# Row fetches by the sync and scalar DMA queues extended to the last, partial round of edge groups

A Trainium2 kernel in raw Bass, reviewed for correctness before it was run.

## The reference

~~~python
import numpy as np
import jax
import jax.numpy as jnp
def _softmax(x, axis=-1):
    return jax.nn.softmax(x, axis=axis)
def _gelu(x):
    return jax.nn.gelu(x, approximate=True)
def _silu(x):
    return jax.nn.silu(x)
def _sigmoid(x):
    return jax.nn.sigmoid(x)
def _layernorm(x, axis=-1, eps=1e-05):
    m = jnp.mean(x, axis=axis, keepdims=True)
    v = jnp.var(x, axis=axis, keepdims=True)
    return (x - m) / jnp.sqrt(v + eps)
def _scatter_add(tgt, idx, src, axis=0):
    return tgt.at[idx].add(src)
def _segment_sum(src, seg, n):
    return jax.ops.segment_sum(src, seg, n)
kernel_name = 'mk_gnn_preln_d1_gnn_r8_425aab'
def setup_inputs(seed: int=0):
    np.random.seed(seed)
    _w = jnp.asarray
    def _rec_inputs():
        import jax
        import jax.numpy as jnp
        _gk = jax.random.key(seed)
        x = -0.000202 + 1 * jax.random.normal(jax.random.fold_in(_gk, 1), (12500, 128), jnp.float32)
        _s = jax.random.randint(jax.random.fold_in(_gk, 2), (100000,), 0, 12500, jnp.int32)
        _d = jax.random.randint(jax.random.fold_in(_gk, 3), (100000,), 0, 12500, jnp.int32)
        _loop = jnp.arange(12500, dtype=jnp.int32)
        src = jnp.concatenate([_s, _d, _loop])
        dst = jnp.concatenate([_d, _s, _loop])
        _o = jnp.argsort(dst, stable=True)
        src = src[_o]
        dst = dst[_o]
        edge_attr_16 = 0.000254156 + 0.999948 * jax.random.normal(jax.random.fold_in(_gk, 11), (212500, 16), jnp.float32)
        return (x, src, dst, edge_attr_16)
    x, src, dst, edge_attr_16 = _rec_inputs()
    def _L0_gnn_setup():
        import jax, jax.numpy as jnp
        import numpy as np
        N, E = (6250, 100000)
        D, ED, L = (128, 16, 3)
        key = jax.random.key(seed)
        ks = jax.random.split(key, 16)
        inp = {'x': jax.random.normal(ks[0], (N, D), jnp.float32), 'edge_index': jax.random.randint(ks[1], (2, E), 0, N, jnp.int64), 'edge_attr': jax.random.normal(ks[2], (E, ED), jnp.float32), 'enc_w': jax.random.normal(ks[3], (D, D), jnp.float32) / np.sqrt(D), 'enc_b': jnp.zeros((D,), jnp.float32), 'edge_w': jax.random.normal(ks[4], (L, ED, D), jnp.float32) / np.sqrt(ED), 'edge_b': jnp.zeros((L, D), jnp.float32), 'mlp_w1': jax.random.normal(ks[5], (L, D, 2 * D), jnp.float32) / np.sqrt(D), 'mlp_b1': jnp.zeros((L, 2 * D), jnp.float32), 'mlp_w2': jax.random.normal(ks[6], (L, 2 * D, D), jnp.float32) / np.sqrt(2 * D), 'mlp_b2': jnp.zeros((L, D), jnp.float32), 'eps': jnp.zeros((L,), jnp.float32), 'out_w': jax.random.normal(ks[7], (D * (L + 1), D), jnp.float32) / np.sqrt(D * (L + 1)), 'out_b': jnp.zeros((D,), jnp.float32)}
        return inp
    _L0_gnn_all = _L0_gnn_setup()
    _L0_gnn_in = {k: v for k, v in _L0_gnn_all.items() if k in ('enc_w', 'enc_b', 'edge_w', 'edge_b', 'mlp_w1', 'mlp_b1', 'mlp_w2', 'mlp_b2', 'eps', 'out_w', 'out_b')}
    del _L0_gnn_all
    return {'x': x, 'src': src, 'dst': dst, 'edge_attr_16': edge_attr_16, 'L0_gnn_enc_w': _L0_gnn_in['enc_w'], 'L0_gnn_enc_b': _L0_gnn_in['enc_b'], 'L0_gnn_edge_w': _L0_gnn_in['edge_w'], 'L0_gnn_edge_b': _L0_gnn_in['edge_b'], 'L0_gnn_mlp_w1': _L0_gnn_in['mlp_w1'], 'L0_gnn_mlp_b1': _L0_gnn_in['mlp_b1'], 'L0_gnn_mlp_w2': _L0_gnn_in['mlp_w2'], 'L0_gnn_mlp_b2': _L0_gnn_in['mlp_b2'], 'L0_gnn_eps': _L0_gnn_in['eps'], 'L0_gnn_out_w': _L0_gnn_in['out_w'], 'L0_gnn_out_b': _L0_gnn_in['out_b']}
def reference(x, src, dst, edge_attr_16, L0_gnn_enc_w, L0_gnn_enc_b, L0_gnn_edge_w, L0_gnn_edge_b, L0_gnn_mlp_w1, L0_gnn_mlp_b1, L0_gnn_mlp_w2, L0_gnn_mlp_b2, L0_gnn_eps, L0_gnn_out_w, L0_gnn_out_b):
    import jax
    import jax.numpy as jnp
    def _L0_gnn_ref(x, edge_index, edge_attr, enc_w, enc_b, edge_w, edge_b, mlp_w1, mlp_b1, mlp_w2, mlp_b2, eps, out_w, out_b):
        import jax, jax.numpy as jnp
        import numpy as np
        N, E = (6250, 100000)
        D, ED, L = (128, 16, 3)
        src = edge_index[0]
        dst = edge_index[1]
        n_nodes = x.shape[0]
        n_layers = eps.shape[0]
        h = x @ enc_w + enc_b
        h_list = [h]
        for l in range(n_layers):
            e = edge_attr @ edge_w[l] + edge_b[l]
            msg = jax.nn.relu(h_list[l][src] + e)
            agg = jax.ops.segment_sum(msg, dst, num_segments=n_nodes)
            z = (1.0 + eps[l]) * h_list[l] + agg
            z = jax.nn.relu(z @ mlp_w1[l] + mlp_b1[l]) @ mlp_w2[l] + mlp_b2[l]
            h_list.append(jax.nn.relu(z))
        hcat = jnp.concatenate(h_list, axis=1)
        return hcat @ out_w + out_b
    edge_index = jnp.stack([src, dst])
    h = jnp.maximum(_layernorm(x, axis=-1), 0.0)
    x = x + _L0_gnn_ref(h, edge_index, edge_attr_16, L0_gnn_enc_w, L0_gnn_enc_b, L0_gnn_edge_w, L0_gnn_edge_b, L0_gnn_mlp_w1, L0_gnn_mlp_b1, L0_gnn_mlp_w2, L0_gnn_mlp_b2, L0_gnn_eps, L0_gnn_out_w, L0_gnn_out_b)
    return x
_drawn_inputs = setup_inputs
def setup_inputs(seed=0):
    import zlib
    import numpy as np
    out = dict(_drawn_inputs(seed))
    spreads = {'L0_gnn_enc_b': (0.0, 0.1),
     'L0_gnn_edge_b': (0.0, 0.1),
     'L0_gnn_mlp_b1': (0.0, 0.1),
     'L0_gnn_mlp_b2': (0.0, 0.1),
     'L0_gnn_eps': (0.0, 0.1),
     'L0_gnn_out_b': (0.0, 0.1)}
    factors = {}
    for name, (base, spread) in spreads.items():
        noise = np.random.default_rng([zlib.crc32(name.encode()), seed]).standard_normal(out[name].shape)
        drawn = base * np.exp(spread * noise) if base else spread * noise
        out[name] = jnp.asarray(drawn.astype(out[name].dtype))
    for name, factor in factors.items():
        out[name] = (out[name] * factor).astype(out[name].dtype)
    return out
~~~

## The kernel before

This version passed the check below.

Parts that the change does not touch are left out, as marked.

~~~python
import concourse.bass as bass
from concourse import mybir
from contextlib import ExitStack
import itertools
P = 128
D = 128
KE = 16
WIN = 64
TG = 4
EP = P
HALVES = ((0, 6), (6, 6))
HB = 6
RING = 12
SLOTS = 16
UT = 4
UC = UT * P
XP = 20
FIRST = 8
LAST = 2
NE_PS = 3
NA_PS = 2
NHOT = 4
ROW_GROUPS = (5, 11)
BY_SYNC = 68
CHUNKS = {"sync": (24, 24, 20), "act": (32, 28)}
S0 = 32
N0 = 4
def gnn_kernel(nc, x_t, src_t, src_g, dst_t, dst_g, ea_t, enc_w, enc_b, edge_w, edge_b, w1, b1, w2, b2,
               eps, out_w, out_b, out, edges, nodes):
    f32, i32, u8 = mybir.dt.float32, mybir.dt.int32, mybir.dt.uint8
    ALU, ACT, AX = mybir.AluOpType, mybir.ActivationFunctionType, mybir.AxisListType
    NT = x_t.shape[1] // D
    NP = NT * P
    NI = NT // UT
    ND = (-(-nodes // P) - LAST) // UT
    NU = ND + 1
    NR = ND * UT + LAST
    NTR = -(-edges // EP)
    NG = -(-NTR // TG)
    GL = NTR - (NG - 1) * TG
    NFULL = (NG - 1) // RING
    REST = NG - NFULL * RING
    NTE = src_t.shape[1]
    NGP = NTE // TG
    NB = NGP // RING * 2
    NBU = NFULL * 2 + sum(REST >= start + n for start, n in HALVES)
    L = w1.shape[0]
    HC = w1.shape[2] // D
    GR = 4
    KA = TG * KE + 1
    parts = [0, FIRST] + list(range(XP, NT + 1, XP))
    NPARTS = len(parts) - 1
    assert NT % XP == 0 and FIRST % UT == 0 and FIRST < XP and XP % UT == 0 and HC == 2 and NI > 8
    assert ND * UT + LAST == -(-nodes // P) and NGP == (NFULL + 1) * RING and NGP <= P * GR and NI <= NBU
    assert sum(CHUNKS["sync"]) == BY_SYNC and sum(CHUNKS["act"]) == EP - BY_SYNC
    assert HALVES[1][0] < REST and all(REST != group + 1 for group in ROW_GROUPS)
    h_table = [nc.dram_tensor(f"h_table{u}", (NR * P, D), f32).ap() for u in range(2)]
    h_units = [h[0:ND * UC, :].rearrange("(i p j) d -> p i (j d)", p=P, j=UT) for h in h_table]
    h_last = [h[ND * UC:NR * P, :].rearrange("(p j) d -> p (j d)", j=LAST) for h in h_table]
    h_bytes = [h.rearrange("n d -> (n d)").bitcast(u8) for h in h_table]
    spans_dram = nc.dram_tensor("spans", (2, NGP), i32).ap()
    ctx = ExitStack()
    with ctx:
        def sb(name, shape, dt=f32):
            return ctx.enter_context(nc.sbuf_tensor(name, shape, dt))
        def sem(name):
            return ctx.enter_context(nc.semaphore(name))
        def sems(name, n):
            return [sem(f"{name}{i}") for i in range(n)]
        out_acc = sb("out_acc", [P, NT, D])
        agg_t = sb("agg_t", [P, NP + WIN])
        rows = sb("rows", [P, SLOTS, TG, D])
        attr = [sb(f"attr{i}", [KA, HB * EP]) for i in range(2)]
        idx = sb("idx", [P, NTE], i32)
        far_idx = sb("far_idx", [P, TG], i32)
        far_attr = sb("far_attr", [KA, EP])
        row_at = sb("row_at", [2, (NFULL + 1) * EP], i32)
        onehot = sb("onehot", [P, NHOT, TG, WIN])
        dst_rel = sb("dst_rel", [P, NTE])
# ... lines 80 to 132 left out
        bank = [ctx.enter_context(nc.psum_tensor(f"bank{i}", [P, 512], f32)) for i in range(8)]
# ... lines 134 to 183 left out
        attr_in = sems("attr_in", 2)
        gathered = sems("gathered", RING)
        row_at_in = sem("row_at_in")
        fetched = sems("fetched", 2)
        e_done = sem("e_done")
        summed = sem("summed")
        relued = sem("relued")
        agg_done = sem("agg_done")
        added = sem("added")
        f_next, f_idx, f_attr, f_rows, f_got, f_e, f_hot, f_sum, f_msg, f_agg, f_add, f_shift, f_all = (
# ... lines 194 to 198 left out
        N_PAR = 6
        N_CONST = 10
        block = ctx.enter_context(nc.Block())
        def by_tile(cols, tiles):
            return cols.rearrange("d (p j) -> d j p", j=tiles)
        def take(eng, s, n):
            eng.wait_ge(s, n)
            eng.sem_clear(s)
# ... lines 207 to 209 left out
        def part_ahead(i):
            return (i + 7) // (XP // UT) + 1, (i + 7) % (XP // UT)
        def load_extra(eng):
            eng.wait_ge(s_ready, 1)
            return eng.value_load(extra[0:1, 0:1], min_val=0, max_val=NP // WIN + 1)
        def far_passes(eng, n, one_pass, after=None, before=None):
            with eng.If(n > 0):
                if before:
                    before()
                with eng.Fori(0, n):
                    one_pass()
                if after:
                    after()
        def load_unit(eng, hb):
            return eng.value_load(unit_at[0:1, bass.ds(hb, 1)], min_val=0, max_val=ND)
        def unit_before(unit):
            return nc.s_assert_within(unit - 1, 0, ND - 1, skip_runtime_bounds_check_because=(
                "the table holds 1 to ND or 0, and 0 is branched around"))
        def real_tiles(body, k):
            return GL if isinstance(body, int) and k == REST - 1 else TG
        def uses_of_slot(slot):
            return NFULL + (slot < REST)
        def uses_of_half(half):
            return NFULL + (REST > HALVES[half][0])
        def in_half(k):
            half = int(k >= HALVES[1][0])
            return half, k - HALVES[half][0]
        def load_left(eng):
            return eng.value_load(unit_at[0:1, NBU:NBU + 1], min_val=0, max_val=ND)
        def nodes_left(eng, first, node_body, before=None):
            with eng.If(first < ND):
                if before:
                    before()
                with eng.Fori(first, ND) as i:
                    node_body(i)
        def load_x(eng, part):
            t = slice(parts[part], parts[part + 1])
            eng.dma_start(out_acc[:, t, :], x_t[:, t.start * D:t.stop * D].rearrange("p (t d) -> p t d", d=D))\
               .then_inc(s_x[part], 16)
        def table_row(l, eng, at):
            byte = eng.snap(at, donate=True, min_val=0, max_val=(NR * P - 1) * (D * 4))
            return h_bytes[l % 2][bass.ds(byte, D * 4)].rearrange("(a d) -> a d", a=1)
        def fetch_rows(eng, l, b, u, first, chunks, named):
            for count in chunks:
                with ExitStack() as held:
                    at = [held.enter_context(eng.register(f"row_at{next(named)}")) for _ in range(count)]
                    eng.load(at, row_at[u:u + 1, bass.ds(b * EP + first, count)])
                    for i in range(count):
                        row = rows[first + i:first + i + 1, ROW_GROUPS[u], TG - 1, :]
                        eng.dma_start(row.bitcast(u8), table_row(l, eng, at[i])).then_inc(fetched[u], 16)
                first += count
        @block.sync
        def _(sp):
            for part in range(2):
                load_x(sp, part)
            for i in range(NI):
                sp.wait_ge(p_biased, i + 1)
                made = p_rows[i % 4].rearrange("p t d -> p (t d)")
                if i < ND:
                    sp.dma_start(h_units[0][:, i, :], made).then_inc(p_stored[i % 4], 16)
                else:
                    sp.dma_start(h_last[0], made[:, 0:LAST * D]).then_inc(p_stored[i % 4], 16)
                if i == 8:
                    sp.dma_start(dst_n, dst_g.rearrange("c (g e) -> c g e", g=GR)).then_inc(s_dst, 16)
                if i == 10:
                    sp.dma_start(dst_i, dst_t).then_inc(s_dst_t, 16)
                if i == 12:
                    sp.dma_start(idx[0:EP, :], src_t).then_inc(idx_in, 16)
                    for u, k in enumerate(ROW_GROUPS):
                        of_group = src_g.rearrange("(b t) e -> b t e", t=RING * TG)[:, k * TG + TG - 1, :]
                        sp.dma_start(row_at[u:u + 1, :].rearrange("a (b e) -> a b e", e=EP), of_group.unsqueeze(0))\
                          .then_inc(row_at_in, 16)
                if i == 14:
                    sp.dma_start(encb[:, :], enc_b).then_inc(s_par, 16)
                    sp.dma_start(b1s[:, :], b1).then_inc(s_par, 16)
                    sp.dma_start(b2s[:, :], b2).then_inc(s_par, 16)
                if i == 18:
                    sp.wait_ge(s_zeroed, 4)
                    for half, (start, n) in enumerate(HALVES):
                        sp.dma_start(attr[half][0:KA - 1, 0:n * EP], ea_t[:, start * EP:(start + n) * EP])\
                          .then_inc(attr_in[half], 16)
                if 0 <= i - (NI - TG - 2) < TG:
                    j = i - (NI - TG - 2)
                    cols = slice(j * D, (j + 1) * D)
                    sp.dma_start(edgew[j * KE:(j + 1) * KE, :, cols], edge_w.rearrange("l k n -> k l n"))\
                      .then_inc(s_edgew, 16)
                    sp.dma_start(edgew[KA - 1:KA, :, cols], edge_b.rearrange("(a l) n -> a l n", a=1))\
# ... lines 297 to 300 left out
                    sp.dma_start(outb[:, :], out_b.partition_broadcast(P)).then_inc(s_par, 16)
            named = itertools.count()
            for l in range(L):
                def far_pass():
                    with sp.Fori(0, NG) as g:
                        take(sp, f_next, 1)
                        sp.dma_start(far_idx[0:EP, :], src_t[:, bass.ds(g * TG, TG)]).then_inc(f_idx, 16)
                        sp.dma_start(far_attr[0:KA - 1, :], ea_t[:, bass.ds(g * EP, EP)]).then_inc(f_attr, 16)
                def fetch_body(b):
                    def freed(group):
                        before = l * NG + group + 1 + S0 - RING
                        if not isinstance(b, int):
                            wait_apart(sp, agg_done, b * RING + before)
                        elif b or l:
                            sp.wait_ge(agg_done, b * RING + before)
                    for u, group in enumerate(ROW_GROUPS):
                        freed(group)
                        fetch_rows(sp, l, b, u, 0, CHUNKS["sync"], named)
                if l == 0:
                    for u in range(4):
                        sp.wait_ge(p_stored[u], (NI + 3 - u) // 4 * 16)
                    sp.wait_ge(s_ready, 1)
                else:
                    sp.wait_ge(stored, l * NU * 16 + 16)
                fetch_body(0)
                with sp.Fori(1, NFULL) as b:
                    fetch_body(b)
                far_passes(sp, load_extra(sp), far_pass)
            sp.wait_ge(o_added, L * NU + N0)
            sp.dma_start(out[:, ND * UT * D:NR * D].rearrange("p (t d) -> p t d", d=D), out_acc[:, ND * UT:NR, :])\
              .then_inc(s_out, 16)
            sp.wait_ge(s_out, 16 * NU)
        @block.gpsimd
        def _(g):
            g.sem_inc(stored, 16)
            g.memset(ident[:, :], 0.0).then_inc(s_const, 1)
            g.iota(iota_i[:, :], pattern=[[1, WIN]], base=0, channel_multiplier=0).then_inc(s_const, 1)
            g.iota(ends_i[:, :], pattern=[[UC, ND]], base=UC, channel_multiplier=0).then_inc(s_const, 1)
            g.iota(block_i[:, :], pattern=[[1, NB]], base=0, channel_multiplier=0).then_inc(s_const, 1)
            g.memset(eps1[:, L:L + 1], 0.0).then_inc(s_const, 1)
            g.memset(lneps[:, :], 1e-5).then_inc(s_const, 1)
            g.memset(agg_t[:, NP:NP + WIN], 0.0).then_inc(s_const, 1)
            for i in range(2):
# ... lines 344 to 351 left out
            for i in range(NI):
                if i * UT in parts:
                    g.wait_ge(s_norm, parts.index(i * UT) + 1)
                if i >= 4:
                    g.wait_ge(p_turn, i - 3)
# ... lines 357 to 360 left out
                last.then_inc(p_norm_g, 1)
            def gather(l, dst, index):
                return g.indirect_dma_start(dst, None, h_table[l % 2], bass.IndirectOffsetOnAxis(ap=index, axis=0))
            for u in range(4):
                g.wait_ge(p_stored[u], (NI + 3 - u) // 4 * 16)
            for l in range(L):
                if l:
                    g.wait_ge(stored, l * NU * 16 + 16)
                def far_pass():
                    with g.Fori(0, NG):
                        take(g, f_idx, 16)
                        for j in range(TG):
                            gather(l, rows[0:EP, 0, j, :], far_idx[0:EP, j:j + 1]).then_inc(f_rows, 16)
                        g.wait_ge(f_rows, 16 * TG)
                        g.inc_swdge_sem([f_rows], [16 * TG], mode="sub")
                        g.sem_inc(f_got, 1)
                for group in range(NG):
                    slot = group % RING
                    if l == 0 and group == 0:
                        g.wait_ge(idx_in, 16)
                    if l == 0 and group == 8:
                        g.wait_ge(s_ready, 1)
                    if l or group >= RING:
                        g.wait_ge(agg_done, l * NG + group + 1 + S0 - RING)
                    tiles = min(TG, NTR - group * TG)
                    if slot in ROW_GROUPS and group < NFULL * RING:
                        tiles = TG - 1
                    elif tiles < TG:
                        g.inc_swdge_sem([gathered[slot]], [16 * (TG - tiles)], mode="add")
                    for t in range(group * TG, group * TG + tiles):
                        gather(l, rows[0:EP, slot, t % TG, :], idx[0:EP, t:t + 1]).then_inc(gathered[slot], 16)
                far_passes(g, load_extra(g), far_pass)
        @block.scalar
        def _(act):
            act.dma_start(encw[:, :], enc_w).then_inc(s_enc, 16)
            act.dma_start(encb_row, enc_b.rearrange("d a -> (a d)").partition_broadcast(P)).then_inc(s_enc, 16)
            for part in range(2, NPARTS):
                load_x(act, part)
            act.wait_ge(s_const, N_CONST)
            nc.scalar.activation(first_root[:, :], lneps[:, :], ACT.Sqrt, bias=lneps[:, 0:1])
            def roots(part):
# ... lines 402 to 405 left out
            def normalise(i):
                if i * UT in parts:
                    act.wait_ge(s_norm, parts.index(i * UT) + 1)
                if i >= 4:
                    act.wait_ge(p_turn, i - 3)
# ... lines 411 to 421 left out
            for i in range(NI):
                keep_turned(i)
                part, u = part_ahead(i)
                if part < NPARTS and u == 4:
                    roots(part)
                if i + 2 < NI:
                    normalise(i + 2)
            act.wait_ge(s_eps, 1)
            for i in range(NI):
# ... lines 431 to 444 left out
                nc.scalar.activation(hid[:, i % 2, :], enc_ps[i % 2][:, :], ACT.Identity, bias=encb[:, 0:1])\
                  .then_inc(h0_ready, 1)
                tiles = UT if i < ND else LAST
                real = slice(i * UC, i * UC + tiles * P)
                seed = dict(func=ACT.Identity, bias=encb1[:, 0:1], scale=eps1[:, 0:1])
# ... lines 450 to 455 left out
            def far_pass():
                with act.Fori(0, NG):
                    take(act, f_sum, 1)
                    nc.scalar.activation(rows[0:EP, 0, :, :], rows[0:EP, 0, :, :], ACT.Relu).then_inc(f_msg, 1)
            n_far = load_extra(act)
            for u in range(4):
# ... lines 462 to 467 left out
            for l in range(L):
# ... lines 469 to 473 left out
                def store(i):
                    n = i + l * NU
                    act.wait_ge(rows_ready, n + (1 + N0))
                    act.dma_start(h_units[(l + 1) % 2][:, bass.ds(i, 1), :],
                                  h_n[:, :, :].rearrange("p t d -> p (t d)").unsqueeze(1)).then_inc(stored, 16)
                def store_last():
                    act.wait_ge(rows_ready, ND + l * NU + (1 + N0))
                    act.dma_start(h_last[(l + 1) % 2], h_n[:, 0:LAST, :].rearrange("p t d -> p (t d)"))\
                       .then_inc(stored, 16)
                def load_attr(first, half, n):
                    act.dma_start(attr[half][0:KA - 1, 0:n * EP], ea_t[:, bass.ds(first * EP, n * EP)])\
                       .then_inc(attr_in[half], 16)
                def store_unit(b, half):
                    unit = load_unit(act, b * 2 + half)
                    with act.If(unit > 0):
                        (store if l < L - 1 else store_out)(unit_before(unit))
                act.wait_ge(stored, l * NU * 16 + 16)
                for u in range(2):
                    fetch_rows(act, l, 0, u, BY_SYNC, CHUNKS["act"], named)
                with act.Fori(0, NFULL - 1) as c:
                    for half, (start, n) in enumerate(HALVES):
                        wait_apart(act, e_done, c * RING + (l * NG + start + n + S0))
                        load_attr((c + 1) * RING + start, half, n)
                        store_unit(c, half)
                        wait_apart(act, agg_done, c * RING + (l * NG + ROW_GROUPS[half] + 1 + S0))
                        fetch_rows(act, l, c + 1, half, BY_SYNC, CHUNKS["act"], named)
                for half, (start, n) in enumerate(HALVES):
                    act.wait_ge(e_done, (NFULL - 1) * RING + l * NG + start + n + S0)
                    load_attr(NFULL * RING + start, half, min(n, REST - start))
                    store_unit(NFULL - 1, half)
                for half, (start, n) in enumerate(HALVES):
                    if REST >= start + n:
                        store_unit(NFULL, half)
                    if l < L - 1:
                        act.wait_ge(e_done, NFULL * RING + l * NG + min(start + n, REST) + S0)
                        load_attr(start, half, n)
                first = load_left(act)
                far_passes(act, n_far, far_pass)
                nodes_left(act, first, store if l < L - 1 else store_out)
                if l < L - 1:
                    store_last()
            act.wait_ge(stored, (L - 1) * NU * 16 + 16)
        @block.tensor
        def _(pe):
            pe.sem_inc(e_done, S0)
            pe.sem_inc(agg_done, S0)
            for s in (z_done, h_done, tr_done, o_done):
                pe.sem_inc(s, N0)
# ... lines 522 to 568 left out
            def edge_terms(dst, cols, l, tiles=TG):
                return nc.tensor.matmul(dst[0:EP, 0:tiles * D], cols, edgew[:, l, 0:tiles * D], start=True, stop=True)
            def window_sums(dst, slot, hot_slot, tiles=TG):
                for j in range(tiles):
                    last = nc.tensor.matmul(dst[:, 0:WIN], rows[0:EP, slot, j, :], onehot[0:EP, hot_slot, j, :],
# ... lines 574 to 576 left out
            for l in range(L):
# ... lines 578 to 584 left out
                def node_z(i, cols=UC):
# ... lines 586 to 588 left out
                    nc.tensor.matmul(zh_ps[:, 0:cols], w1s[:, 0:D], moving, start=True, stop=True).then_inc(z_done, 1)
                    pe.wait_ge(rows_ready, (L - 1) * NU + N0 if l == L - 1 else n + N0)
                    nc.tensor.matmul(zt_ps[:, 0:cols], w1s[:, D:2 * D], moving, start=True, stop=True).then_inc(z_done, 1)
                def node_h(i, cols=UC):
# ... lines 593 to 615 left out
                def edge_body(b, groups):
# ... lines 617 to 623 left out
                    def sums(k):
                        pe.wait_ge(relued, first_group + (k + 1))
                        window_sums(agg_ps[k % NA_PS], k, k % NHOT, real_tiles(b, k)).then_inc(agg_done, 1)
                    for k in range(min(2, groups)):
                        e_terms(k)
                    for k in range(groups):
# ... lines 630 to 636 left out
                        if kk in (1, 2, 3) and in_full:
                            with pe.If(unit > 0):
                                if kk == 1:
                                    wait_apart(pe, added, first_group + (HALVES[half][0] + S0))
                                    node_z(unit_before(unit))
                                elif kk == 2:
# ... lines 643 to 645 left out
                def all_added():
                    wait_apart(pe, added, l * NG + (NG + S0))
                with pe.Fori(0, NFULL) as b:
                    edge_body(b, RING)
# ... lines 650 to 658 left out
        def _(dve):
# ... lines 660 to 669 left out
            dve.wait_ge(s_const, N_CONST)
            def tile_stats(part, first, n):
                if first == 0:
                    dve.wait_ge(s_x[part], 16)
# ... lines 674 to 690 left out
            def bias_rows(i):
# ... lines 692 to 696 left out
                v.tensor_tensor(p_rows[i % 4], h_ps[i % 2][:, :].rearrange("p (t d) -> p t d", d=D),
                                encb_row.unsqueeze(1).broadcast_to([P, UT, D]), ALU.add).then_inc(p_biased, 1)
            def find_spans():
                dve.wait_ge(s_dst, 16)
                own(v.tensor_reduce(lo[:, 0, :], dst_n, AX.X, ALU.min))
                own(v.tensor_reduce(lo[:, 1, :], dst_n, AX.X, ALU.max))
                own(v.tensor_tensor(span[:, :], lo[:, 1, :], lo[:, 0, :], ALU.subtract))
                own(v.tensor_copy(spans_i[:, 0, :], lo[:, 0, :]))
                v.tensor_copy(spans_i[:, 1, :], span[:, :]).then_inc(s_span, 1)
            def find_units():
                dve.wait_ge(s_sp_in, 64)
                dve.wait_ge(s_dst_t, 16)
                own(v.tensor_reduce(span_max[:, :], span_row[:, :], AX.X, ALU.max))
                own(v.tensor_single_scalar(extra[:, :], span_max[:, :], WIN.bit_length() - 1, ALU.arith_shift_right))
                own(v.tensor_scalar(no_far[:, :], extra[:, :], 0.0, None, ALU.is_equal))
                cur = 0
                in_rounds = base_row[:, :].rearrange("a (b r) -> a b r", r=RING)
                low = later_lo[cur][:, 0:NB].rearrange("a (b h) -> a b h", h=2)
                for half, (start, n) in enumerate(HALVES):
                    own(v.tensor_reduce(low[:, :, half], in_rounds[:, :, start:start + n], AX.X, ALU.min))
                reach = 1
                while reach < NB:
                    own(v.tensor_tensor(later_lo[1 - cur][:, 0:NB], later_lo[cur][:, 0:NB],
                                        later_lo[cur][:, reach:NB + reach], ALU.min))
                    cur, reach = 1 - cur, 2 * reach
                own(v.tensor_tensor(below, later_lo[cur][:, 0:NB].unsqueeze(2).broadcast_to([1, NB, ND]),
                                    ends[:, :].unsqueeze(1).broadcast_to([1, NB, ND]), ALU.is_ge))
                done = later_lo
                own(v.tensor_reduce(done[0][:, NB:2 * NB], below, AX.X, ALU.add))
# ... lines 726 to 730 left out
                cur, reach = 0, 1
                while reach < NB:
                    own(v.tensor_tensor(done[1 - cur][:, NB:2 * NB], done[cur][:, NB:2 * NB],
                                        done[cur][:, NB - reach:2 * NB - reach], ALU.min))
                    cur, reach = 1 - cur, 2 * reach
                own(v.tensor_scalar(done[cur][:, NB:2 * NB], done[cur][:, NB:2 * NB], 1.0, None, ALU.min))
                own(v.tensor_scalar(upto[:, 0:1], block_f[:, 0:1], 0.0, None, ALU.mult))
                own(v.tensor_tensor(upto[:, 1:NB + 1], done[cur][:, NB:2 * NB], block_f[:, :], ALU.add))
                own(v.tensor_tensor(done[0][:, 0:NB], upto[:, 1:NB + 1], upto[:, 0:NB], ALU.subtract))
                own(v.tensor_tensor(done[0][:, 0:NB], done[0][:, 0:NB], upto[:, 1:NB + 1], ALU.mult))
                own(v.tensor_copy(unit_at[:, 0:NB], done[0][:, 0:NB]))
                own(v.tensor_copy(unit_at[:, NBU:NBU + 1], upto[:, NBU:NBU + 1]))
                own(v.tensor_tensor(dst_rel[0:EP, :].rearrange("p (g t) -> p g t", t=TG),
                                    dst_i.rearrange("p (g t) -> p g t", t=TG),
                                    base_all[0:EP, :].unsqueeze(2).broadcast_to([EP, NGP, TG]), ALU.subtract))
                dve.wait_ge(row_at_in, 32)
                own(v.tensor_scalar(row_at[:, :], row_at[:, :], float(D * 4), None, ALU.mult))
                dve.sem_inc(s_ready, 1)
            tile_stats(0, 0, FIRST)
            variance(0)
            tile_stats(1, 0, 4)
            scale_and_shift(0)
            tile_stats(1, 4, XP - FIRST - 4)
            variance(1)
            tile_stats(2, 0, 5)
            scale_and_shift(1)
            tile_stats(2, 5, 5)
            for i in range(NI):
                bias_rows(i)
                part, u = part_ahead(i)
                if part == 2 and u < 4:
                    tile_stats(2, 10 if u == 2 else 14, 4 if u == 2 else 6)
                elif part < NPARTS and u < 4:
                    tile_stats(part, u * (XP // 4), XP // 4)
                if part < NPARTS and u == 3:
                    variance(part)
                if part < NPARTS and u == 4:
                    scale_and_shift(part)
            find_spans()
# ... lines 770 to 777 left out
            own(v.tensor_copy(outb_ps.rearrange("p (t d) -> p t d", d=D),
                              outb[:, :].unsqueeze(1).broadcast_to([P, UT, D])))
            for i in range(NI):
                if i == 6:
# ... lines 782 to 789 left out
            dve.wait_ge(outb_added, NI)
            def one_hot(slot, numbers, g, tiles=TG):
                return v.tensor_tensor(onehot[0:EP, slot, 0:tiles, :],
                                       numbers[0:EP, :].unsqueeze(1).broadcast_to([EP, tiles, WIN]),
                                       dst_rel[0:EP, bass.ds(g * TG, tiles)].unsqueeze(2).broadcast_to([EP, tiles, WIN]),
                                       ALU.is_equal)
            def load_base(table, g):
                return dve.value_load(table[0:1, bass.ds(g, 1)], min_val=0, max_val=NP)
            def add_window(base, ps):
                cols = agg_t[:, bass.ds(base, WIN)]
                return v.tensor_tensor(cols, ps[:, 0:WIN], cols, ALU.add)
            def add_terms(slot, ps, tiles=TG):
                part = rows[0:EP, slot, 0:tiles, :]
                return v.tensor_tensor(part, ps[0:EP, 0:tiles * D].rearrange("p (t d) -> p t d", d=D), part, ALU.add)
            def far_pass():
                v.tensor_scalar(iota_far[:, :], iota_far[:, :], float(WIN), None, ALU.add).then_inc(f_shift, 1)
                v.tensor_scalar(far_row[:, :], far_row[:, :], float(WIN), float(NP), ALU.add, ALU.min)\
                 .then_inc(f_shift, 1)
                take(dve, f_shift, 2)
                with dve.Fori(0, NG) as g:
                    dve.sem_inc(f_next, 1)
# ... lines 811 to 816 left out
                    add_window(base, agg_ps[0]).then_inc(f_add, 1)
                    take(dve, f_add, 1)
            def windows_back():
                v.tensor_copy(iota_far[:, :], iota[:, :]).then_inc(f_shift, 1)
                v.tensor_copy(far_row[:, :], base_row[:, :]).then_inc(f_shift, 1)
                take(dve, f_shift, 2)
                dve.sem_inc(f_all, 1)
            dve.wait_ge(o0_added, NI)
            own(v.tensor_copy(iota_ps, iota[:, :]))
            dve.wait_ge(seeded0, NI)
            n_far = load_extra(dve)
            bases = [dve.alloc_register(f"base{k}") for k in range(RING)]
            for l in range(L):
                dve.wait_ge(seeded, l * NU + N0)
                def relu_z(i, cols=UC):
                    n = l * NU + i
                    for c, ps in enumerate((zh_ps, zt_ps)):
                        dve.wait_ge(z_done, n * HC + (c + 1 + N0))
                        v.tensor_scalar(hid[:, c, 0:cols], ps[:, 0:cols], b1s[:, l * HC + c:l * HC + c + 1], 0.0,
                                        ALU.add, ALU.max).then_inc(hid_ready, 1)
                def relu_h(i, cols=UC):
                    n = l * NU + i
                    dve.wait_ge(h_done, n + (1 + N0))
                    dve.wait_ge(o_done, n + N0)
                    dve.wait_ge(seeded, (L - 1) * NU + N0 if l == L - 1 else n + N0)
                    v.tensor_scalar(h_t[:, 0:cols], zh_ps[:, 0:cols], b2s[:, l:l + 1], 0.0, ALU.add, ALU.max)\
                     .then_inc(h_ready, 1)
                def node_body(i):
# ... lines 845 to 860 left out
                def edge_body(b, groups):
                    first_group = b * RING + l * NG
                    def accumulate(k):
                        base = dve.snap(bases[k], min_val=0, max_val=NP)
                        dve.wait_ge(agg_done, first_group + (k + 1 + S0))
                        dve.wait_ge(added, first_group + (k + S0))
                        add_window(base, agg_ps[k % NA_PS]).then_inc(added, 1)
                    for k in range(groups):
                        half, kk = in_half(k)
                        in_full = groups >= sum(HALVES[half])
                        if kk == 0:
                            if in_full:
                                unit = load_unit(dve, b * 2 + half)
                            dve.load(bases[k:k + HALVES[half][1]], base_row[0:1, bass.ds(b * RING + k, HALVES[half][1])])
                        tiles = real_tiles(b, k)
                        one_hot(k % NHOT, iota_ps, b * RING + k, tiles)
                        if k >= 2:
                            accumulate(k - 2)
                        less = k in ROW_GROUPS
                        by_rows = less and not isinstance(b, int)
                        if by_rows:
                            wait_apart(dve, e_done, first_group + (k + 1 + S0))
                            take(dve, fetched[ROW_GROUPS.index(k)], 16 * EP)
                        else:
                            dve.wait_ge(e_done, first_group + (k + 1 + S0))
                        in_layer = NFULL * (TG - less) + TG * (k < REST)
                        dve.wait_ge(gathered[k], (b * (TG - less) + (l * in_layer + TG - by_rows)) * 16)
                        part = rows[0:EP, k, 0:tiles, :]
                        total = e_ps[k % NE_PS][0:EP, 0:tiles * D].rearrange("p (t d) -> p t d", d=D)
                        v.tensor_tensor(total, total, part, ALU.add).then_inc(summed, 1)
                        dve.wait_ge(summed, first_group + (k + 1 + S0))
                        v.tensor_scalar(part, total, 0.0, None, ALU.max).then_inc(relued, 1)
                        if kk in (2, 3, 4) and in_full:
                            with dve.If(unit > 0):
                                (relu_z, relu_h, node_take)[kk - 2](unit_before(unit))
                    for k in range(max(groups - 2, 0), groups):
                        accumulate(k)
                with dve.Fori(0, NFULL) as b:
                    edge_body(b, RING)
                edge_body(NFULL, REST)
                first = load_left(dve)
                far_passes(dve, n_far, far_pass, windows_back, lambda: dve.wait_ge(added, l * NG + (NG + S0)))
                nodes_left(dve, first, node_body)
                relu_z(ND, LAST * P)
                relu_h(ND, LAST * P)
                node_take(ND, LAST)
def _node_order(n):
# ... lines 908 to 910 left out
    order = np.arange(tiles * P).reshape(tiles, P).T.copy()
    for first, count in [(i * UT, UT) for i in range(units)] + [(units * UT, LAST)]:
        order[:, first:first + count] = first * P + np.arange(P * count).reshape(P, count)
    return order
def kernel(x, src, dst, edge_attr_16, L0_gnn_enc_w, L0_gnn_enc_b, L0_gnn_edge_w, L0_gnn_edge_b, L0_gnn_mlp_w1,
           L0_gnn_mlp_b1, L0_gnn_mlp_w2, L0_gnn_mlp_b2, L0_gnn_eps, L0_gnn_out_w, L0_gnn_out_b):
# ... lines 917 to 920 left out
    n, e = x.shape[0], src.shape[0]
    ep = -(-e // (EP * TG * RING)) * EP * TG * RING
    src_p = np.zeros(ep, src.dtype)
    src_p[:e] = src
# ... lines 925 to 931 left out
    arrays = {
        "x_t": np.ascontiguousarray(x_p[order]).reshape(P, -1),
        "src_t": np.ascontiguousarray(src_p.reshape(-1, EP).T),
        "src_g": src_p.reshape(-1, EP),
        "dst_t": np.ascontiguousarray(dst_p.reshape(-1, EP).T),
        "dst_g": dst_p.reshape(-1, EP * TG * 4),
# ... lines 938 to 951 left out
    args = {k: nc.dram_tensor(k, a.shape, mybir.dt.from_np(a.dtype), kind="ExternalInput").ap()
            for k, a in arrays.items()}
    args["out"] = nc.dram_tensor("out", arrays["x_t"].shape, mybir.dt.float32, kind="ExternalOutput").ap()
# ... lines 955 to 961 left out
~~~

## The change

In the full rounds of twelve groups, two groups per round already have the last of their four tiles fetched row by row from the sync and scalar queues, which spares the gpsimd engine two indirect gathers per round. The change does the same in the final round, which has only eight groups. There the two groups are 5 and 6 (`LAST_ROW_GROUPS`), since slot 11 does not occur. The slots of the fetched rows, gpsimd's gathers and the Vector engine's waits for `fetched` choose their groups through `row_groups`.

~~~diff
--- before.py
+++ after.py
@@ -20,8 +20,9 @@
 NE_PS = 3
 NA_PS = 2
 NHOT = 4
 ROW_GROUPS = (5, 11)
+LAST_ROW_GROUPS = (5, 6)
 BY_SYNC = 68
 CHUNKS = {"sync": (24, 24, 20), "act": (32, 28)}
 S0 = 32
 N0 = 4
@@ -52,9 +53,9 @@
     NPARTS = len(parts) - 1
     assert NT % XP == 0 and FIRST % UT == 0 and FIRST < XP and XP % UT == 0 and HC == 2 and NI > 8
     assert ND * UT + LAST == -(-nodes // P) and NGP == (NFULL + 1) * RING and NGP <= P * GR and NI <= NBU
     assert sum(CHUNKS["sync"]) == BY_SYNC and sum(CHUNKS["act"]) == EP - BY_SYNC
-    assert HALVES[1][0] < REST and all(REST != group + 1 for group in ROW_GROUPS)
+    assert HALVES[1][0] < REST and max(LAST_ROW_GROUPS) < REST - 1
     h_table = [nc.dram_tensor(f"h_table{u}", (NR * P, D), f32).ap() for u in range(2)]
     h_units = [h[0:ND * UC, :].rearrange("(i p j) d -> p i (j d)", p=P, j=UT) for h in h_table]
     h_last = [h[ND * UC:NR * P, :].rearrange("(p j) d -> p (j d)", j=LAST) for h in h_table]
     h_bytes = [h.rearrange("n d -> (n d)").bitcast(u8) for h in h_table]
@@ -224,8 +225,10 @@
             return eng.value_load(unit_at[0:1, bass.ds(hb, 1)], min_val=0, max_val=ND)
         def unit_before(unit):
             return nc.s_assert_within(unit - 1, 0, ND - 1, skip_runtime_bounds_check_because=(
                 "the table holds 1 to ND or 0, and 0 is branched around"))
+        def row_groups(body):
+            return LAST_ROW_GROUPS if isinstance(body, int) and body == NFULL else ROW_GROUPS
         def real_tiles(body, k):
             return GL if isinstance(body, int) and k == REST - 1 else TG
         def uses_of_slot(slot):
             return NFULL + (slot < REST)
@@ -254,9 +257,9 @@
                 with ExitStack() as held:
                     at = [held.enter_context(eng.register(f"row_at{next(named)}")) for _ in range(count)]
                     eng.load(at, row_at[u:u + 1, bass.ds(b * EP + first, count)])
                     for i in range(count):
-                        row = rows[first + i:first + i + 1, ROW_GROUPS[u], TG - 1, :]
+                        row = rows[first + i:first + i + 1, row_groups(b)[u], TG - 1, :]
                         eng.dma_start(row.bitcast(u8), table_row(l, eng, at[i])).then_inc(fetched[u], 16)
                 first += count
         @block.sync
         def _(sp):
@@ -276,10 +279,12 @@
                 if i == 12:
                     sp.dma_start(idx[0:EP, :], src_t).then_inc(idx_in, 16)
                     for u, k in enumerate(ROW_GROUPS):
                         of_group = src_g.rearrange("(b t) e -> b t e", t=RING * TG)[:, k * TG + TG - 1, :]
-                        sp.dma_start(row_at[u:u + 1, :].rearrange("a (b e) -> a b e", e=EP), of_group.unsqueeze(0))\
-                          .then_inc(row_at_in, 16)
+                        full = row_at[u:u + 1, 0:NFULL * EP].rearrange("a (b e) -> a b e", e=EP)
+                        sp.dma_start(full, of_group[0:NFULL, :].unsqueeze(0)).then_inc(row_at_in, 16)
+                        tile = (NFULL * RING + LAST_ROW_GROUPS[u]) * TG + TG - 1
+                        sp.dma_start(row_at[u:u + 1, NFULL * EP:], src_g[tile:tile + 1, :]).then_inc(row_at_in, 16)
                 if i == 14:
                     sp.dma_start(encb[:, :], enc_b).then_inc(s_par, 16)
                     sp.dma_start(b1s[:, :], b1).then_inc(s_par, 16)
                     sp.dma_start(b2s[:, :], b2).then_inc(s_par, 16)
@@ -312,9 +317,9 @@
                         if not isinstance(b, int):
                             wait_apart(sp, agg_done, b * RING + before)
                         elif b or l:
                             sp.wait_ge(agg_done, b * RING + before)
-                    for u, group in enumerate(ROW_GROUPS):
+                    for u, group in enumerate(row_groups(b)):
                         freed(group)
                         fetch_rows(sp, l, b, u, 0, CHUNKS["sync"], named)
                 if l == 0:
                     for u in range(4):
@@ -324,8 +329,9 @@
                     sp.wait_ge(stored, l * NU * 16 + 16)
                 fetch_body(0)
                 with sp.Fori(1, NFULL) as b:
                     fetch_body(b)
+                fetch_body(NFULL)
                 far_passes(sp, load_extra(sp), far_pass)
             sp.wait_ge(o_added, L * NU + N0)
             sp.dma_start(out[:, ND * UT * D:NR * D].rearrange("p (t d) -> p t d", d=D), out_acc[:, ND * UT:NR, :])\
               .then_inc(s_out, 16)
@@ -382,9 +388,9 @@
                         g.wait_ge(s_ready, 1)
                     if l or group >= RING:
                         g.wait_ge(agg_done, l * NG + group + 1 + S0 - RING)
                     tiles = min(TG, NTR - group * TG)
-                    if slot in ROW_GROUPS and group < NFULL * RING:
+                    if slot in row_groups(group // RING):
                         tiles = TG - 1
                     elif tiles < TG:
                         g.inc_swdge_sem([gathered[slot]], [16 * (TG - tiles)], mode="add")
                     for t in range(group * TG, group * TG + tiles):
@@ -500,8 +506,10 @@
                 for half, (start, n) in enumerate(HALVES):
                     act.wait_ge(e_done, (NFULL - 1) * RING + l * NG + start + n + S0)
                     load_attr(NFULL * RING + start, half, min(n, REST - start))
                     store_unit(NFULL - 1, half)
+                    act.wait_ge(agg_done, (NFULL - 1) * RING + l * NG + LAST_ROW_GROUPS[half] + 1 + S0)
+                    fetch_rows(act, l, NFULL, half, BY_SYNC, CHUNKS["act"], named)
                 for half, (start, n) in enumerate(HALVES):
                     if REST >= start + n:
                         store_unit(NFULL, half)
                     if l < L - 1:
@@ -742,9 +750,9 @@
                 own(v.tensor_copy(unit_at[:, NBU:NBU + 1], upto[:, NBU:NBU + 1]))
                 own(v.tensor_tensor(dst_rel[0:EP, :].rearrange("p (g t) -> p g t", t=TG),
                                     dst_i.rearrange("p (g t) -> p g t", t=TG),
                                     base_all[0:EP, :].unsqueeze(2).broadcast_to([EP, NGP, TG]), ALU.subtract))
-                dve.wait_ge(row_at_in, 32)
+                dve.wait_ge(row_at_in, 64)
                 own(v.tensor_scalar(row_at[:, :], row_at[:, :], float(D * 4), None, ALU.mult))
                 dve.sem_inc(s_ready, 1)
             tile_stats(0, 0, FIRST)
             variance(0)
@@ -875,17 +883,17 @@
                         tiles = real_tiles(b, k)
                         one_hot(k % NHOT, iota_ps, b * RING + k, tiles)
                         if k >= 2:
                             accumulate(k - 2)
-                        less = k in ROW_GROUPS
-                        by_rows = less and not isinstance(b, int)
-                        if by_rows:
+                        if k in row_groups(b):
                             wait_apart(dve, e_done, first_group + (k + 1 + S0))
-                            take(dve, fetched[ROW_GROUPS.index(k)], 16 * EP)
+                            take(dve, fetched[row_groups(b).index(k)], 16 * EP)
                         else:
                             dve.wait_ge(e_done, first_group + (k + 1 + S0))
-                        in_layer = NFULL * (TG - less) + TG * (k < REST)
-                        dve.wait_ge(gathered[k], (b * (TG - less) + (l * in_layer + TG - by_rows)) * 16)
+                        per_full = TG - (k in ROW_GROUPS)
+                        per_last = (TG - (k in LAST_ROW_GROUPS)) * (k < REST)
+                        here = TG - (k in row_groups(b))
+                        dve.wait_ge(gathered[k], (b * per_full + (l * (NFULL * per_full + per_last) + here)) * 16)
                         part = rows[0:EP, k, 0:tiles, :]
                         total = e_ps[k % NE_PS][0:EP, 0:tiles * D].rearrange("p (t d) -> p t d", d=D)
                         v.tensor_tensor(total, total, part, ALU.add).then_inc(summed, 1)
                         dve.wait_ge(summed, first_group + (k + 1 + S0))
~~~

## The check

The check is the build for the chip, then a run in the instruction-level simulator with its race detector on. The run must end, and the outputs must be finite and agree with the reference within bounds. The ways it can end:

A. it passes
B. a data race: two accesses to the same memory (SBUF, PSUM or DRAM) that nothing orders, a PSUM bank conflict among them
C. a semaphore race: a wait that different increments can meet, or an increment or clear that is not ordered with a wait and can change what the wait sees
D. deadlock or hang: instructions wait on each other for ever, whether the build finds the cycle, the simulator stops, or the run times out
E. NaN or inf turns up in an output or on the way
F. wrong values: finite, but they differ from the reference by more than the check allows
G. a read of memory that was never written or still holds another tile's data, or an access out of bounds
H. the build refuses the kernel: no space, an operand or instruction that the hardware rules do not allow, or a check of the builder such as low-precision accumulation
I. the chip stops the program with an error

## The review, before the run

Sizes: 212500 edges give NTR = 1661, NG = 416, GL = 1, NFULL = 34, REST = 8, NGP = 420. The last round holds groups 408 to 415, and its row groups are 413 (slot 5) and 414 (slot 6). The new assertion holds, since 6 < 7.

**Row addresses: safe.** The last tiles are 1655 and 1659, both real. `row_at` has 35·128 columns, of which 34·128 come from `full` and 128 from the second DMA. Four DMAs of 16 match `wait_ge(row_at_in, 64)`.

**`gathered` counts: safe.**
- Slot 5 gets 3 per full round and 3 in the last.
- Slot 6 gets 4 per full round and 3 in the last.
- Slot 11 gets 3 per full round and none in the last.
- Slot 7 gets 1 real gather plus 3 added.
- `per_full`, `per_last` and `here` reproduce these, and gpsimd uses `row_groups(group // RING)` with a plain int.

**Reuse of `rows` slots: safe.** In layer 0, before writing slot 5, both queues wait for `agg_done` ≥ 434, which is group 401 summed. Before slot 6 they wait for ≥ 435, which is group 402 summed. Those are the previous users of the two slots. At a layer change the `agg_done` threshold for slot 5 is too low on its own, but the `stored` wait covers it.

**Registers and build: nothing new in kind.** `b * EP` becomes static, register names stay unique, and at most 32 are held at once. `wait_apart` with an int already occurs in `all_added`.

**`fetched[u]`: the doubtful place.** There is one semaphore per u, filled by 128 DMAs of 16. It is consumed by `take(dve, fetched[row_groups(b).index(k)], 16 * EP)`, a wait for 2048 followed by a clear. Fetches for the next round may increment it only after that clear.

In the full rounds the slot-free wait gives this order as a side effect. Slot 11 is free once group 12b+11 is summed. That sum follows the group's `relued`, which follows the take of `fetched[1]` on the Vector engine. For u = 0 slot 5 is used in both lists, so group 401's sum still follows the take of `fetched[0]`.

For u = 1 the last round moves from slot 11 to slot 6, and the side effect is lost:
- Round 33's `fetched[1]` is taken at k = 11, group 407. Of the values of `agg_done`, only ≥ 440 would prove that take.
- Sync's `freed(6)` waits for 34·12 + 6 + 1 + 32 − 12 = 435, which is only group 402 summed. It then issues 68 DMAs that increment `fetched[1]`.
- Scalar's `LAST_ROW_GROUPS[half] + 1 + S0` also gives 435. Its earlier `e_done` ≥ 440 shows only that group 407's edge terms were multiplied, and the tensor engine does that ahead of the Vector engine.
- `store_unit(NFULL - 1, 1)` is conditional, and its unit is handled after k = 10 at the latest, still before the take at k = 11.

So when group 402's sum completes, the Vector engine may still have groups 403 to 407 ahead of it. The DMAs for group 414 can raise `fetched[1]` while the wait for group 407 is pending. That wait can then be met by the wrong increments. The `sem_clear` can also wipe out increments that belong to group 414, after which group 414's own wait for 2048 would never be met.

The Trainium skill's "DMA: Bandwidth & Descriptors" warns of this when two DMAs in flight share a semaphore: a wait can pass before the earlier data has landed. No other wait on sync or scalar closes the gap, and it recurs in every layer. A race detector that goes by ordering will report the semaphore before any value goes wrong. A hang at group 414 or a read of half-landed slot 11 would be the later symptom.

**Numerics:** the arithmetic is unchanged.

Least trust: the u = 1 fetch for round NFULL on sync and scalar against the take of `fetched[1]` at group 407.

A 7%, B 5%, C 78%, D 6%, E 0.5%, F 1%, G 1%, H 1%, I 0.5%.
Forecast: C.

## The result

The version failed with a semaphore race.

~~~text
SemaphoreRace: Activation (I-18260) increments semaphore 167:fetched1 from 0 to 16 but is not ordered after DVE (I-22552), which cleared it: on hardware the increment may land before that and be discarded.
~~~

## The repair

A later version passed the same check. Against the failing version:

~~~diff
--- before.py
+++ after.py
@@ -179,19 +179,19 @@
         seeded = sem("seeded")
         o_added = sem("o_added")
         stored = sem("stored")
         p_stored = sems("p_stored", 4)
         s_w = sem("s_w")
         idx_in = sem("idx_in")
         attr_in = sems("attr_in", 2)
         gathered = sems("gathered", RING)
         row_at_in = sem("row_at_in")
-        fetched = sems("fetched", 2)
+        fetched = sems("fetched", 3)
         e_done = sem("e_done")
         summed = sem("summed")
         relued = sem("relued")
         agg_done = sem("agg_done")
         added = sem("added")
         f_next, f_idx, f_attr, f_rows, f_got, f_e, f_hot, f_sum, f_msg, f_agg, f_add, f_shift, f_all = (
             sem(n) for n in ("f_next", "f_idx", "f_attr", "f_rows", "f_got", "f_e", "f_hot", "f_sum", "f_msg",
                              "f_agg", "f_add", "f_shift", "f_all"))
         s_out = sem("s_out")
@@ -222,18 +222,20 @@
                 if after:
                     after()
         def load_unit(eng, hb):
             return eng.value_load(unit_at[0:1, bass.ds(hb, 1)], min_val=0, max_val=ND)
         def unit_before(unit):
             return nc.s_assert_within(unit - 1, 0, ND - 1, skip_runtime_bounds_check_because=(
                 "the table holds 1 to ND or 0, and 0 is branched around"))
         def row_groups(body):
             return LAST_ROW_GROUPS if isinstance(body, int) and body == NFULL else ROW_GROUPS
+        def fetched_of(body, u):
+            return fetched[2 if u and row_groups(body) == LAST_ROW_GROUPS else u]
         def real_tiles(body, k):
             return GL if isinstance(body, int) and k == REST - 1 else TG
         def uses_of_slot(slot):
             return NFULL + (slot < REST)
         def uses_of_half(half):
             return NFULL + (REST > HALVES[half][0])
         def in_half(k):
             half = int(k >= HALVES[1][0])
             return half, k - HALVES[half][0]
@@ -253,19 +255,19 @@
             byte = eng.snap(at, donate=True, min_val=0, max_val=(NR * P - 1) * (D * 4))
             return h_bytes[l % 2][bass.ds(byte, D * 4)].rearrange("(a d) -> a d", a=1)
         def fetch_rows(eng, l, b, u, first, chunks, named):
             for count in chunks:
                 with ExitStack() as held:
                     at = [held.enter_context(eng.register(f"row_at{next(named)}")) for _ in range(count)]
                     eng.load(at, row_at[u:u + 1, bass.ds(b * EP + first, count)])
                     for i in range(count):
                         row = rows[first + i:first + i + 1, row_groups(b)[u], TG - 1, :]
-                        eng.dma_start(row.bitcast(u8), table_row(l, eng, at[i])).then_inc(fetched[u], 16)
+                        eng.dma_start(row.bitcast(u8), table_row(l, eng, at[i])).then_inc(fetched_of(b, u), 16)
                 first += count
         @block.sync
         def _(sp):
             for part in range(2):
                 load_x(sp, part)
             for i in range(NI):
                 sp.wait_ge(p_biased, i + 1)
                 made = p_rows[i % 4].rearrange("p t d -> p (t d)")
                 if i < ND:
@@ -880,19 +882,19 @@
                             if in_full:
                                 unit = load_unit(dve, b * 2 + half)
                             dve.load(bases[k:k + HALVES[half][1]], base_row[0:1, bass.ds(b * RING + k, HALVES[half][1])])
                         tiles = real_tiles(b, k)
                         one_hot(k % NHOT, iota_ps, b * RING + k, tiles)
                         if k >= 2:
                             accumulate(k - 2)
                         if k in row_groups(b):
                             wait_apart(dve, e_done, first_group + (k + 1 + S0))
-                            take(dve, fetched[row_groups(b).index(k)], 16 * EP)
+                            take(dve, fetched_of(b, row_groups(b).index(k)), 16 * EP)
                         else:
                             dve.wait_ge(e_done, first_group + (k + 1 + S0))
                         per_full = TG - (k in ROW_GROUPS)
                         per_last = (TG - (k in LAST_ROW_GROUPS)) * (k < REST)
                         here = TG - (k in row_groups(b))
                         dve.wait_ge(gathered[k], (b * per_full + (l * (NFULL * per_full + per_last) + here)) * 16)
                         part = rows[0:EP, k, 0:tiles, :]
                         total = e_ps[k % NE_PS][0:EP, 0:tiles * D].rearrange("p (t d) -> p t d", d=D)
                         v.tensor_tensor(total, total, part, ALU.add).then_inc(summed, 1)
~~~

## Which parts matter

Each of these was run through the same check:

- only the part of the repair at lines 188 to 188 (from `fetched = sems("fetched", 2)`) of the failing version: failed with a semaphore race, as before
- only the part of the repair at lines 231 to 231 (from `def real_tiles(body, k):`) of the failing version: failed with a semaphore race, as before
- the repair without its part at lines 188 to 188 (from `fetched = sems("fetched", 2)`) of the failing version: was refused by the build ("IndexError: list index out of range /   line 335, in _: fetch_body(NFULL) /   line 325, in fetch_body: fetch_rows(sp, l, b, u, 0, CHUNKS["sync"], named)")
- the repair without its part at lines 262 to 262 (from `eng.dma_start(row.bitcast(u8), table_row(l, eng, at[i])).then_inc(fetc`) of the failing version: failed with a semaphore race, as before
- the repair without its part at lines 889 to 889 (from `take(dve, fetched[row_groups(b).index(k)], 16 * EP)`) of the failing version: deadlocked ("DeadlockException: Deadlock detected! / simulate(): machine quiescent with 25 timeline(s) still parked — deadlock: /   core 0 I-18398: parked on SemWait { wait: SyncWait { sync_type: semaphore, id: 141, ant_name: Some("rows_ready"), wait_mode: sem_ge_imm, wait_value: Some(29), wait_reg: None }, receive_overhead_ns: 4 }")

## Why

**The fault.** `fetched[u]` is filled by 128 row DMAs of 16. The Vector engine empties it with `take(dve, fetched[row_groups(b).index(k)], 16 * EP)`, which waits for 2048 and then calls `sem_clear`. Row DMAs for a later round may increment it only after that clear.

No line states that order. In the full rounds it follows from the reuse of the slot: a fetch waits on `agg_done` until the previous group in the same slot is summed. That group's sum waits for its `relued`, and the Vector engine writes that after the take.

The change gives the last round a second row group in slot 6 instead of slot 11 and counts it on `fetched[1]` too. The waits now protect slot 6, while the last clear of the semaphore belongs to slot 11. With NG = 416, NFULL = 34, RING = 12 and S0 = 32:

- Round 33 takes `fetched[1]` at k = 11, which is group 407. Its sum brings `agg_done` to 407 + 1 + 32 = 440.
- For round 34, scalar waits with `LAST_ROW_GROUPS[half] + 1 + S0`. In layer 0 that is 33·12 + 6 + 1 + 32 = 435, which is group 402 summed. Sync's `freed(6)` gives the same 435.
- Scalar's `e_done` wait is 440 as well, but that shows only the tensor engine's edge terms for group 407. The Vector engine itself waits for that count before the take.

So the increments of round 34 and the clear of group 407 are unordered. The tool reports such a pair: Activation raises `fetched1` "from 0 to 16" and "is not ordered after DVE (I-22552), which cleared it". In that run the clear came first, but nothing forced it.

**The repair.** `fetched_of` sends the last round's second group to a third semaphore, on the DMA side and on the Vector side. `fetched[1]` then serves slot 11 only, and the slot's wait covers its clear again. For sync in layer 1, round 0 the wait is 416 + 12 + 32 − 12 = 448, which is all 416 groups of layer 0. `fetched[2]` is used once per layer, and its next increments come a whole layer later. This cures the order and does not merely silence the check.

**The parts.**
- The third semaphore alone, or the helper alone, changes no use and races as before.
- Without the larger list, the build stops with an `IndexError` at `fetch_body(NFULL)`.
- Without the change to `then_inc`, the last round's DMAs still raise `fetched[1]`, and the race remains. Moving the increments is therefore what removes it.
- Without the change to `take`, the run deadlocks. In code order the Vector engine takes group 414's rows in `edge_body(NFULL, REST)`, and only later runs the layer's last node steps. Scalar's `store_last` waits for `rows_ready`, in layer 0 for 24 + 1 + 4 = 29, the value in the message. So scalar waits for the Vector engine, which waits for 2048 on `fetched[1]`, which the last round's DMAs no longer fill; the next DMAs that would fill it belong to layer 1 and wait for `stored`, which needs `store_last`.

The split of the `row_at` load, the wait for 64 and the `gathered` arithmetic stand unchanged in the passing version and have nothing to do with the fault.

**Not settled.** The message does not give the layer, nor why Activation was reported rather than sync, which has the same gap. The order of scalar's round 0 fetches after the previous layer rests on the `stored` wait, and part of that chain is in lines left out above.

## On a chip

It could do harm, depending on timing: a row DMA's increment that lands before the clear is lost, so group 414's wait for 2048 would never be met, or it could let group 407's wait pass before slot 11 has landed. This rests on the code, the tool's words "may land before that and be discarded", and the Trainium skill's "DMA: Bandwidth & Descriptors", which reports waits passing early when DMAs in flight share a semaphore. No chip run is shown.

## The review in hindsight

The forecast was right, and so was the cause. The deciding step was to ask what orders the next increments after the clear, and to notice that the slot wait gave this only "as a side effect". The review then put numbers on both sides: 435 for the wait, 440 for the value that would prove the take. It also checked u = 0 by the same route and found it safe because slot 5 is in both lists, and it dismissed scalar's `e_done` wait for the right reason.

One looseness: "the Vector engine may still have groups 403 to 407 ahead of it" fits sync. Scalar has also passed `e_done` at 440, and with `NE_PS = 3` the tensor engine would need an earlier group's bank back before group 407's edge terms, so the window on that side is probably narrower. The order of the tensor engine's calls that would show it is in lines left out above, and the conclusion does not depend on it.

## What to carry to other kernels

When a semaphore is cleared by its consumer, find the wait that orders each later increment after that clear. If that order comes only from a wait on buffer reuse, the semaphore and the buffer have to change together, or a wait that proves the clear has to be added. A change that points the same semaphore at another slot, in one special round or tail, needs this count again: compare the value the producer waits for with the value that proves the clear. One semaphore per slot in flight helps to keep the two tied, but the slot's wait must still be checked to follow the clear.
